# A change to a kernel

A Trainium2 kernel in raw Bass. Each change is traced through the code before it is run; then its result is given, and at the end why.

## The inputs

From the reference program:

~~~python
kernel_name = 'mk_audio_tower_d1_tok_audfeat256_r4_8f0d27'
~~~

The reference program's inputs, by name, type and shape:

~~~text
x: float32 [64, 1, 10240]
L0_tok_conv0_w: float32 [128, 1, 10]
L0_tok_conv0_b: float32 [128]
L0_tok_conv1_w: float32 [128, 128, 8]
L0_tok_conv1_b: float32 [128]
L0_tok_conv2_w: float32 [128, 128, 4]
L0_tok_conv2_b: float32 [128]
L0_tok_conv3_w: float32 [128, 128, 4]
L0_tok_conv3_b: float32 [128]
L0_tok_n0_w: float32 [128]
L0_tok_n0_b: float32 [128]
L0_tok_n1_w: float32 [128]
L0_tok_n1_b: float32 [128]
L0_tok_n2_w: float32 [128]
L0_tok_n2_b: float32 [128]
L0_tok_n3_w: float32 [128]
L0_tok_n3_b: float32 [128]
L0_tok_n4_w: float32 [128]
L0_tok_n4_b: float32 [128]
L0_tok_mlp_w1: float32 [128, 512]
L0_tok_mlp_b1: float32 [512]
L0_tok_mlp_w2: float32 [512, 512]
L0_tok_mlp_b2: float32 [512]
L0_tok_mlp_w3: float32 [512, 1]
L0_tok_mlp_b3: float32 [1]
L0_attn_Q: float32 [8, 32, 64]
L0_attn_K: float32 [8, 32, 64]
L0_attn_VO: float32 [8, 64, 64]
L0_ffn_hl_w: float32 [4, 16, 64]
L0_ffn_hl_b: float32 [4, 16]
L0_ffn_wq: float32 [4, 4, 16, 16]
L0_ffn_wk: float32 [4, 16, 16]
L0_ffn_wv: float32 [4, 16, 16]
L0_ffn_gate_w: float32 [4, 4, 64]
L0_ffn_gate_b: float32 [4, 4]
L0_ffn_ln_g: float32 [16]
L0_ffn_ln_b: float32 [16]
L0_ffn_fc1_w: float32 [16, 16]
L0_ffn_fc1_b: float32 [16]
L0_ffn_fc2_w: float32 [16, 16]
L0_ffn_fc2_b: float32 [16]
L0_ffn_fnorm_g: float32 [16]
L0_ffn_fnorm_b: float32 [16]
L0_ffn_fgate_w: float32 [4, 64]
~~~

## The kernel

This version passes the check below. Parts that the changes do not touch are left out, as marked.

~~~python
from contextlib import ExitStack
import numpy as np
import concourse.bass as bass
from concourse import mybir
F32 = mybir.dt.float32
BF16 = mybir.dt.bfloat16
F32R = mybir.dt.float32r
ALU = mybir.AluOpType
ACT = mybir.ActivationFunctionType
AX = mybir.AxisListType
P = 128
B = 64
C = 128
BANK = 512
# ... lines 15 to 19 left out
T = L3
TN = T // 2
DMLP = 512
G = 4
NGRP = B // G
WIN = K0 + 1
WROWS = 16
JW = P // WROWS
NQ = JW // 2
# ... lines 29 to 34 left out
def mark(eng, sem):
    eng.sem_inc(sem, 1)
# ... lines 37 to 57 left out
def size(entries):
    return sum(int(np.prod(shape)) for _, _, shape in entries)
class Weights:
    def __init__(self, area, sem):
        self.place = {}
        for entries, at in ((MLP_KEPT, 0), (MLP_RAW, size(MLP_KEPT)), (LATER, size(MLP_KEPT))):
            for name, parts, shape in entries:
                n = int(np.prod(shape))
                v = area[0:parts, at:at + n]
                self.place[name] = v.rearrange("p (a b) -> p a b", b=shape[1]) if len(shape) == 2 else v
                at += n
# ... lines 69 to 71 left out
    def load(self, eng, d, entries, signal):
        for name, _, _ in entries:
# ... lines 74 to 83 left out
def conv_phase(nc, sem, d, wts, feat, spare):
    with ExitStack() as ph:
        def tmp(name, shape, dt=F32):
            return ph.enter_context(nc.sbuf_tensor("cv_" + name, shape, dt))
        HI, LO = 0, 1
        PASSES = ((HI, HI), (HI, LO), (LO, HI))
# ... lines 90 to 97 left out
        rows = tmp("rows", [P, NX * JW, WROWS])
        w0 = tmp("w0", [P, C])
        n0bw = tmp("n0bw", [P, C])
        w0f = tmp("w0f", [P, 2, C])
        w0s = tmp("w0s", [P, 2, 2, C], F32R)
        w0T = tmp("w0T", [C, P])
        n0w = tmp("n0w", [P, C])
        wmask = tmp("wmask", [P, P])
        rowsel = tmp("rowsel", [P, JW])
# ... lines 107 to 114 stand in the diff
        taps = {"c1": K1, "c2": K2, "c3": K3}
        w = feat[:, 0:(K1 + K2 + K3) * C].rearrange("p (k c) -> p k c", c=C)
        ws = tmp("ws", [P, 2, K1 + K2 + K3, C], F32R)
        first_tap = {"c1": 0, "c2": K1, "c3": K1 + K2}
        wmean = tmp("wmean", [P, 1 + K1 + K2 + K3])
        cols = tmp("cols", [P, 9])
        bc = tmp("bc", [P, 3])
        h0 = [tmp(f"h0_{i}", [P, 2, R0, M], F32R) for i in range(2)]
        h1 = tmp("h1", [P, 2, G, R1_, M], F32R)
# ... lines 124 to 139 stand in the diff
        s_pprep = sem("s_pprep")
        s_a0 = sem("s_a0")
        s_hi0 = sem("s_hi0")
        s_a0free = sem("s_a0free")
        s_halo0 = sem("s_halo0")
        s_z, s_zused = sem("s_z"), sem("s_zused")
        s_v = sem("s_v")
        s_sdx, s_rcx = sem("s_sdx"), sem("s_rcx")
        s_rows, s_tr = sem("s_rows"), sem("s_tr")
# ... lines 149 to 156 stand in the diff
        TILES = [("c1", 0), ("c2", 1), ("c1", 1), ("c3", 0), ("c1", 2), ("c2", 0), ("c1", 3)]
        SLOTS = len(TILES)
        COL = {"c1": (3, 4), "c2": (5, 6), "c3": (7, 8)}
        BIAS = {"c1": 0, "c2": 1, "c3": 2}
        def slots(i):
            if isinstance(i, int) and i == NGRP:
                return [(0, "c2", 1), (1, "c3", 0)]
            return [(t, k, a) for t, (k, a) in enumerate(TILES)
                    if not (isinstance(i, int) and i == 0 and (k, a) in (("c2", 1), ("c3", 0)))]
        def n_of(i, t):
            if isinstance(i, int) and i == 0:
                return {0: 1, 2: 2, 4: 3, 5: 4, 6: 5}[t]
            if isinstance(i, int) and i == NGRP:
                return SLOTS * NGRP - 1 + t
            return i * SLOTS + (t - 1)
        def n12_of(i, t):
            if isinstance(i, int) and i == 0:
                return n_of(i, t)
            if isinstance(i, int) and i == NGRP:
                return (SLOTS - 1) * NGRP
            return i * (SLOTS - 1) + (t - (1 if t >= 3 else 0))
        def bank_of(i, u, t):
            if isinstance(i, int):
                return (n_of(i, t) - 1) % 2
            return (u + t) % 2
        def prev(i, t):
            at = [x[0] for x in slots(i)].index(t)
            if at > 0:
                return (i,) + slots(i)[at - 1]
            if isinstance(i, int) and i == 0:
                return None
            return (i - 1, SLOTS - 1) + TILES[-1]
        def set_at(i, t):
            if TILES[t][0] != "c1":
                return None
            s = TILES[t][1] + 1
            if s == G and isinstance(i, int) and i == NGRP - 1:
                return None
            return i * G + s, s % 2, s == G
        def first_after(i, t, at):
            return t == min(x[0] for x in slots(i) if x[0] >= at)
        def ahead(i):
            return not isinstance(i, int) or i + 2 < NGRP
        def iterations(eng, body):
            body(0, 0)
            body(1, 1)
            with eng.Fori(1, NGRP // 2 - 1) as pair:
                for u in range(2):
                    body(pair * 2 + u, u)
            body(NGRP - 2, 0)
            body(NGRP - 1, 1)
        def part_of(kind, part, which):
            if kind == "c1":
                return h1[:, which, part, PAD2:PAD2 + S2 * S3, :]
# ... lines 211 to 222 left out
        def _(sp):
            sp.dma_start(xw[0][:, :], d["x"][:, 0, :]).then_inc(s_x, 16)
            for t, n in ((w0, "w0"), (wmask, "wmask"), (ident, "ident"), (cols, "cols"), (n0bw, "n0bw"),
# ... lines 226 to 233 left out
            with sp.Fori(0, NGRP // 2 - 1) as pair:
                for u in range(2):
                    sp.wait_ge(s_split, pair * 2 + (u + 1))
                    mark(sp, s_spmark)
# ... lines 238 to 240 left out
        def _(pool):
            def edges0(m, buf):
                pool.wait_ge(s_a0free, (m + 1) * NQ)
                mark(pool, s_poolmark)
                h, e = h0[buf], R0 - PAD1
                pool.tensor_copy(h[:, :, 0:PAD1, 1:M], h[:, :, e - PAD1:e, 0:M - 1]).then_inc(s_halo0, 1)
                pool.tensor_copy(h[:, :, e:R0, 0:M - 1], h[:, :, PAD1:2 * PAD1, 1:M]).then_inc(s_halo0, 1)
                for to, at in ((0, 4), (1, 3)):
                    pool.tensor_copy(h[:, :, to, 0:1], h[:, :, at, 0:1]).then_inc(s_halo0, 1)
                for to, at in ((e, e - 2), (e + 1, e - 3)):
                    pool.tensor_copy(h[:, :, to, M - 1:M], h[:, :, at, M - 1:M]).then_inc(s_halo0, 1)
            def edges(i, t, kind, part):
                pool.wait_ge(s_lo, n12_of(i, t))
                mark(pool, s_poolmark)
                if kind == "c1":
                    v, e = h1[:, :, part, :, :].unsqueeze(2), R1_ - 1
                else:
                    v, e = h2[:, :, 2 * part:2 * part + 2, :, :], R2 - 1
# ... lines 259 to 262 left out
            def spread(g):
                pool.wait_ge(s_rcx, g + 1)
                if not isinstance(g, int) or g > 0:
                    pool.wait_ge(s_tr, g)
                mark(pool, s_poolmark)
                pool.tensor_copy(rows[:, :, 0:WROWS - 1], rcx[:, :].unsqueeze(2).broadcast_to((P, NX * JW, WROWS - 1))).then_inc(s_rows, 1)
            def split(g, u):
                pool.wait_ge(s_xn, g + 1)
                if not isinstance(g, int) or g >= 2:
                    pool.wait_ge(s_a0, (g - 1) * (G * NQ))
                mark(pool, s_poolmark)
                pool.tensor_copy(xs[u][:, HI, :], xw[u][:, :]).then_inc(s_xhi, 1)
# ... lines 275 to 299 stand in the diff
            pe.transpose(pa[:, 0, 0:P], w0[:, :], ident[:, :]).then_inc(s_pprep, 1)
            pe.wait_ge(s_prep, 4)
            pe.matmul(pa[:, 1, 0:P], w0T[:, :], w0T[:, :], start=True, stop=True).then_inc(s_pprep, 1)
            pe.matmul(pa[:, 2, 0:3], onesm[:, :], cols[:, 0:3], start=True, stop=True).then_inc(s_pprep, 1)
            def stat_z(g, u, sets):
                pe.wait_ge(s_x, (g + 1) * 16)
                if sets is not None:
                    pe.wait_ge(s_a0free, sets)
                for hf in range(2):
# ... lines 309 to 317 left out
            def stat_t(g, sets):
# ... lines 319 to 321 left out
                mark(pe, s_pemark)
                for x in range(NX):
                    m = pe.transpose(pa[:, x // NT, (x % NT) * P:(x % NT + 1) * P],
                                     rows[:, x * JW:(x + 1) * JW, :].rearrange("p j r -> p (j r)"), ident[:, :])
                m.then_inc(s_tr, 1)
            def conv0(m, gp, s):
                x = xs[gp][:, :, s * CH0:(s + 1) * CH0]
                if not isinstance(m, int) or m > 0:
                    pe.wait_ge(s_a0free, m * NQ)
                for j in range(2):
                    for k, (a, b) in enumerate(PASSES):
                        for q in range(NQ):
                            rows_q = slice(q * 2 * WROWS, (q + 1) * 2 * WROWS)
                            mm = pe.matmul(pa[:, q, :].rearrange("p (b j m) -> p j b m", b=2, m=M)[:, j, :, :], w0s[rows_q, a, j, :],
                                           x[rows_q, b, :].rearrange("p (b m) -> p b m", m=M), start=(k == 0), stop=(k == 2))
                            if (j, k) == (1, 2):
# ... lines 338 to 354 stand in the diff
                if kind == "c1":
                    pe.wait_ge(s_halo0, (i * G + (part + 1)) * 6)
                    src = [h0[part % 2][:, :, k:k + S1 * (S2 * S3 - 1) + 1:S1, :] for k in range(K1)]
                elif kind == "c2":
                    pe.wait_ge(s_halo, (n12_of(i, 2) if part == 0 else n12_of(i - 1, 6)) * 4)
                    src = [h1[:, :, 2 * part:2 * part + 2, k:k + S2 * (S3 - 1) + 1:S2, :] for k in range(K2)]
                else:
                    pe.wait_ge(s_halo, ((SLOTS - 1) * NGRP if isinstance(i, int) and i == NGRP else n12_of(i, 1)) * 4)
                    src = [h2[:, :, :, k, :] for k in range(K3)]
                total = len(PASSES) * taps[kind]
# ... lines 365 to 377 stand in the diff
                    if s:
                        m, _, nxt = s
                        if nxt:
                            pe.wait_ge(s_split, i + 2)
                        if ahead(i) and part == 1:
                            pe.wait_ge(s_zused, i + 3)
                        if ahead(i) and part == 2:
                            pe.wait_ge(s_sdx, i + 3)
# ... lines 386 to 394 stand in the diff
                        stat_v(i + 2, (i * G + 3) * NQ)
                    if ahead(i) and (kind, part) == ("c1", 2):
                        stat_t(i + 2, (i * G + 4) * NQ)
            pe.wait_ge(s_prep, 5)
            for g in range(2):
                stat_z(g, g, None)
                stat_v(g, None)
                pe.wait_ge(s_sdx, g + 1)
                stat_t(g, None)
                pe.wait_ge(s_xn, g + 1)
            pe.wait_ge(s_w0prep, 4)
            pe.wait_ge(s_split, 1)
            conv0(0, 0, 0)
# ... lines 408 to 421 stand in the diff
                act.wait_ge(s_v, g + 1)
# ... lines 423 to 442 stand in the diff
                act.wait_ge(s_yn, n)
                act.activation(part_of(kind, part, HI), shaped(kind, yn[b][:, :]), ACT.Relu,
                               bias=cols[:, COL[kind][1]:COL[kind][1] + 1]).then_inc(s_relu, 1)
            def body(i, u):
                for t, kind, part in slots(i):
                    n, b = n_of(i, t), bank_of(i, u, t)
                    before = prev(i, t)
# ... lines 450 to 458 stand in the diff
                    if before and kind != "c1":
                        relu(*before, n - 1, 1 - b)
            act.wait_ge(s_w0, 8 * 16)
            act.wait_ge(s_prep, 1)
            deviation_x(0)
            deviation_x(1)
            take0(0, 0)
# ... lines 466 to 475 stand in the diff
            def prep(ins, sem=s_prep):
# ... lines 477 to 484 stand in the diff
            prep(dve.tensor_reduce(wmean[:, 0:1], w0[:, :], AX.X, ALU.add))
            prep(dve.tensor_scalar(wmean[:, 0:1], wmean[:, 0:1], 1.0 / C, None, ALU.mult))
            prep(dve.tensor_scalar(w0[:, :], w0[:, :], wmean[:, 0:1], None, ALU.subtract))
            dve.wait_ge(s_pprep, 1)
            prep(dve.tensor_copy(w0T[:, :], pa[:, 0, 0:P]))
            dve.wait_ge(s_pprep, 3)
            dve.tensor_tensor(gram[:, :], pa[:, 1, 0:P], wmask[:, :], ALU.mult)
            dve.tensor_scalar(selv[:, :], rowsel[:, :], 1.0 / (C - 1), None, ALU.mult)
            dve.tensor_tensor(bc[:, :], cols[:, 0:3], pa[:, 2, 0:3], ALU.subtract)
            prep(dve.tensor_tensor(w0[:, :], w0[:, :], n0w[:, :], ALU.mult))
            def products(g, u):
# ... lines 496 to 498 left out
                dve.tensor_tensor(prod[:, :].rearrange("p (a n) -> p a n", a=2), pa[:, 0:2, :],
                                  xw[u][:, :].rearrange("p (a n) -> p a n", a=2), ALU.mult).then_inc(s_zused, 1)
            def inverse_x(g):
                dve.wait_ge(s_sdx, g + 1)
                if not isinstance(g, int) or g > 0:
                    dve.wait_ge(s_rows, g)
                dve.reciprocal(rcx[:, :], sdx[:, :]).then_inc(s_rcx, 1)
            def normalise_x(g, u):
# ... lines 507 to 544 stand in the diff
                                  ALU.subtract).then_inc(s_lo, 1)
            def windows(i, u, t):
                if ahead(i) and first_after(i, t, 1):
                    products(i + 2, u)
                if ahead(i) and first_after(i, t, 3):
                    inverse_x(i + 2)
                if ahead(i) and t == 5:
                    normalise_x(i + 2, u)
            def body(i, u):
                for t, kind, part in slots(i):
# ... lines 555 to 569 stand in the diff
            inverse_x(0)
            prep(dve.tensor_tensor(w0[:, :], w0[:, :], n0bw[:, :], ALU.add), s_w0prep)
            prep(dve.tensor_tensor(w0f[:, :, :], w0[:, :].unsqueeze(1).broadcast_to((P, 2, C)),
                                   parity[:, :].unsqueeze(2).broadcast_to((P, 2, C)), ALU.mult), s_w0prep)
            prep(dve.tensor_copy(w0s[:, HI, :, :], w0f[:, :, :]), s_w0prep)
            prep(dve.tensor_tensor(w0s[:, LO, :, :], w0f[:, :, :], w0s[:, HI, :, :].bitcast(F32), ALU.subtract), s_w0prep)
            normalise_x(0, 0)
            products(1, 1)
            inverse_x(1)
            normalise_x(1, 1)
            dve.wait_ge(s_wts, 3 * 16)
            m = wmean[:, 1:]
            prep(dve.tensor_reduce(m, w[:, :, :], AX.X, ALU.add), s_wprep)
            prep(dve.tensor_scalar(m, m, 1.0 / C, None, ALU.mult), s_wprep)
            prep(dve.tensor_tensor(w[:, :, :], w[:, :, :], m.unsqueeze(2).broadcast_to((P, K1 + K2 + K3, C)), ALU.subtract), s_wprep)
            dve.tensor_copy(ws[:, HI, :, :], w[:, :, :]).then_inc(s_whi, 1)
            dve.wait_ge(s_whi, 1)
            prep(dve.tensor_tensor(ws[:, LO, :, :], w[:, :, :], ws[:, HI, :, :].bitcast(F32), ALU.subtract), s_wprep)
            take0(0, 0)
# ... lines 589 to 599 stand in the diff
    HI, LO = 0, 1
    PASSES = ((HI, HI), (HI, LO), (LO, HI))
    DM = DMLP
    KT = DM // P
    NT = B * T // BANK
    BT = BANK // T
    with ExitStack() as ph:
        def tmp(name, shape, dt=F32):
            return ph.enter_context(nc.sbuf_tensor("ml_" + name, shape, dt))
# ... lines 609 to 616 left out
        ones = tmp("ones", [P, 1])
        p1 = ph.enter_context(nc.psum_tensor("ml_p1", [P, 2, BANK], F32))
        p2 = ph.enter_context(nc.psum_tensor("ml_p2", [P, KT, BANK], F32))
        p3 = ph.enter_context(nc.psum_tensor("ml_p3", [P, B], F32))
# ... lines 621 to 629 left out
        def _(sp):
# ... lines 631 to 633 left out
        def _(pe):
            wts.wait_mlp(pe)
            pe.wait_ge(s_ws, 2)
            def body(it, r, has):
                c = it * 2 + r
                if has(0):
                    for m in range(KT):
# ... lines 641 to 643 left out
                        for i, (a, b) in enumerate(PASSES):
                            m1 = pe.matmul(p1[:, m % 2, :], w1s[:, a, m * P:(m + 1) * P], fs[r % 2][:, b, :], start=(i == 0), stop=(i == 2))
                        m1.then_inc(s_m1, 1)
                if has(2):
                    pe.wait_ge(s_acc, (c - 1) * KT)
                    for q in range(BT):
                        col = (c - 2) * BT + q
                        out = p3[:, col:col + 1] if isinstance(col, int) else p3[:, bass.ds(col, 1)]
                        m3 = pe.matmul(out, acc[r % 2][:, q * T:(q + 1) * T], ones[:, :], start=True, stop=True)
# ... lines 653 to 664 left out
        def _(act):
            wts.wait_mlp(act)
            def body(it, r, has):
                c = it * 2 + r
                for m in range(KT):
                    if has(0):
                        act.wait_ge(s_m1, c * KT + (m + 1))
                        ge(act, s_zs, (c - 1) * KT + (m + 1))
                        act.activation(z1[:, m, :], p1[:, m % 2, :], ACT.Gelu, bias=b12[:, 0, m:m + 1]).then_inc(s_g1, 1)
                for m in range(KT):
                    if has(1):
# ... lines 676 to 678 left out
                        act.activation(z2[1 - r % 2][:, m, :], p2[:, m, :], ACT.Gelu, bias=b12[:, 1, m:m + 1]).then_inc(s_g2, 1)
            steps(act, NT, 2, 2, body)
            act.wait_ge(s_m3, NT)
            act.activation(imp[:, :], p3[:, :], ACT.Sigmoid, bias=b3[:, 0:1]).then_inc(s_sig, 1)
        @block.vector
        def _(dve):
# ... lines 685 to 691 left out
            def body(it, r, has):
# ... lines 693 to 699 left out
                for m in range(KT):
                    if has(2):
                        dve.wait_ge(s_g2, (c - 2) * KT + (m + 1))
                        if m == 0:
                            ge(dve, s_m3, c - 3)
                            dve.tensor_scalar(acc[r % 2][:, :], z2[r % 2][:, m, :], w3[:, m:m + 1], None, ALU.mult).then_inc(s_acc, 1)
                        else:
                            dve.wait_ge(s_acc, (c - 2) * KT + m)
                            dve.scalar_tensor_tensor(acc[r % 2][:, :], z2[r % 2][:, m, :], w3[:, m:m + 1], acc[r % 2][:, :],
                                                     ALU.mult, ALU.add).then_inc(s_acc, 1)
# ... lines 710 to 718 left out
def pool_phase(nc, sem, wts, feat, imp, tok):
    NB = BANK // TN
    NT = B // NB
    with ExitStack() as ph:
        def tmp(name, shape, dt=F32):
            return ph.enter_context(nc.sbuf_tensor("po_" + name, shape, dt))
        ident, upto, before, centre, iota, gb = (wts[n] for n in ("ident", "upto", "before", "centre", "iota", "n4"))
        one = tmp("one", [P, P])
        epsc = tmp("epsc", [P, 1])
# ... lines 728 to 731 left out
        XB = BANK // P
        vcol = tmp("vcol", [P, 1])
        sd, rc = tmp("sd", [P, XB]), tmp("rc", [P, XB])
        diag = tmp("diag", [P, XB, P])
        fin = [tmp(f"fin{i}", [P, NB * T]) for i in range(2)]
        fT = [tmp(f"fT{i}", [P, NB * T]) for i in range(2)]
        pooled, cen, sq, yn = ([tmp(f"{n}{i}", [P, BANK]) for i in range(2)] for n in ("pooled", "cen", "sq", "yn"))
        pt = ph.enter_context(nc.psum_tensor("po_pt", [P, NB * T], F32))
        pp = ph.enter_context(nc.psum_tensor("po_pp", [P, BANK], F32))
        py = ph.enter_context(nc.psum_tensor("po_py", [P, 2, BANK], F32))
        pv = ph.enter_context(nc.psum_tensor("po_pv", [P, XB], F32))
        pr = ph.enter_context(nc.psum_tensor("po_pr", [P, BANK], F32))
# ... lines 744 to 746 left out
        s_var, s_dev, s_rec, s_norm, s_relu = (sem("po_" + n) for n in ("var", "dev", "rec", "norm", "relu"))
        s_cev = sem("po_cev")
        s_x, s_share, s_wm, s_diag, s_sp = (sem("po_" + n) for n in ("x", "share", "wm", "diag", "sp"))
        block = ph.enter_context(nc.Block())
        @block.gpsimd
        def _(pool):
            wts.wait(pool)
            pool.wait_ge(s_rec, 1)
            for j in range(NT):
                if j >= 2:
                    pool.wait_ge(s_pool, j - 1)
                for a in range(2):
                    ge(pool, s_wm, j)
                    pool.tensor_tensor(share[a][:, :, :], cs[:, a, j * NB:(j + 1) * NB].unsqueeze(2).broadcast_to((P, NB, TN)),
                                       iota[:, 0:TN].unsqueeze(1).broadcast_to((P, NB, TN)), ALU.subtract).then_inc(s_x, 1)
# ... lines 762 to 769 left out
        def _(pe):
            wts.wait(pe)
            pe.wait_ge(s_imp, 1)
            pe.matmul(pr[:, 0:B], one[:, :], imp[:, :], start=True, stop=True).then_inc(s_sum, 1)
            pe.wait_ge(s_imp, 3)
            pe.matmul(pp[:, 0:B], upto[:, :], imp[:, :], start=True, stop=True)
            pe.matmul(pp[:, B:2 * B], before[:, :], imp[:, :], start=True, stop=True).then_inc(s_sum, 1)
            def body(it, r, has):
                j = it * 2 + r
                if has(4):
                    pe.wait_ge(s_diag, j - 3)
                    ge(pe, s_norm, j - 4)
                    pe.matmul(pr[:, :], one[:, :], diag[:, :, :].rearrange("p x c -> p (x c)"), start=True, stop=True).then_inc(s_sp, 1)
                if has(3):
# ... lines 784 to 787 left out
                    m.then_inc(s_var, 1)
# ... lines 789 to 808 left out
        def _(act):
            wts.wait(act)
            def body(it, r, has):
# ... lines 812 to 817 left out
                if has(3):
                    act.wait_ge(s_var, j - 2)
                    ge(act, s_diag, j - 3)
                    act.activation(sd[:, :], pv[:, :], ACT.Sqrt, bias=epsc[:, 0:1]).then_inc(s_dev, 1)
# ... lines 822 to 827 left out
                if has(2):
                    act.wait_ge(s_cen, j - 1)
                    ge(act, s_var, j - 3)
                    act.activation(sq[r][:, :], py[:, r, :], ACT.Square).then_inc(s_sq, 1)
# ... lines 832 to 834 left out
        def _(dve):
# ... lines 836 to 840 left out
            dve.reciprocal(rsum[:, :], pr[:, 0:B]).then_inc(s_imp, 1)
            dve.wait_ge(s_imp, 2)
            dve.scalar_tensor_tensor(imp[:, :], imp[:, :], float(TN), rsum[:, :], ALU.mult, ALU.mult).then_inc(s_imp, 1)
# ... lines 844 to 847 left out
            def body(it, r, has):
# ... lines 849 to 853 left out
                if has(4):
# ... lines 855 to 857 left out
                    dve.tensor_tensor(yn[r][:, :], cen[r][:, :], pr[:, :], ALU.mult).then_inc(s_norm, 1)
                if has(3):
                    dve.wait_ge(s_dev, j - 2)
                    dve.reciprocal(rc[:, :], sd[:, :]).then_inc(s_rec, 1)
                    dve.wait_ge(s_rec, j - 1)
                    ge(dve, s_sp, j - 3)
                    dve.tensor_tensor(diag[:, :, :], ident.unsqueeze(1).broadcast_to((P, XB, P)),
                                      rc[:, :].unsqueeze(2).broadcast_to((P, XB, P)), ALU.mult).then_inc(s_diag, 1)
# ... lines 866 to 874 left out
def layernorm(dve, act, s_v, s_a, count, x, out, work, stat, groups, width, eps):
# ... lines 876 to 878 left out
    def vector():
        dve.tensor_reduce(stat[:, 0, 0:groups], xv, AX.X, ALU.add).then_inc(s_v, 1)
        dve.wait_ge(s_v, count + 1)
        dve.tensor_scalar(stat[:, 0, 0:groups], stat[:, 0, 0:groups], 1.0 / width, None, ALU.mult).then_inc(s_v, 1)
# ... lines 883 to 887 left out
        dve.reciprocal(stat[:, 1, 0:groups], stat[:, 1, 0:groups]).then_inc(s_v, 1)
        dve.wait_ge(s_v, count + 5)
        return dve.tensor_tensor(ov, ov, bc(stat[:, 1, 0:groups]), ALU.mult)
    def scalar():
# ... lines 892 to 894 left out
        act.activation(stat[:, 1, 0:groups], stat[:, 1, 0:groups], ACT.Sqrt, bias=eps, scale=1.0 / width).then_inc(s_a, 1)
    return vector, scalar
D = TN
H1, R1 = 8, 32
NH, NE, DH = 4, 4, 16
def norm_phase(nc, sem, name, tok, xn):
    with ExitStack() as ph:
        work = ph.enter_context(nc.sbuf_tensor(name + "_work", [P, B, D], F32))
        stat = ph.enter_context(nc.sbuf_tensor(name + "_stat", [P, 2, B], F32))
        epsc = ph.enter_context(nc.sbuf_tensor(name + "_eps", [P, 1], F32))
# ... lines 905 to 908 left out
        def _(dve):
# ... lines 910 to 914 left out
        def _(act):
            a()
def attn_phase(nc, sem, wts, xn, tok):
    GB = BANK // P
    NG = B // GB
    HB = P // R1
# ... lines 921 to 923 left out
    with ExitStack() as ph:
        def tmp(name, shape, dt=F32):
            return ph.enter_context(nc.sbuf_tensor("at_" + name, shape, dt))
        def bank(name, shape):
            return ph.enter_context(nc.psum_tensor("at_" + name, shape, F32))
        ident, wqk, vo = wts["ident"], wts["wqk"], wts["vo"]
# ... lines 930 to 945 left out
        s_pemark, s_poolmark = sem("at_pemark"), sem("at_poolmark")
        s_s, s_max, s_sub, s_exp, s_t, s_ev = (sem("at_" + n) for n in ("s", "max", "sub", "exp", "t", "ev"))
        s_pv, s_rs, s_ctx, s_ct, s_cev, s_pr, s_add = (sem("at_" + n) for n in ("pv", "rs", "ctx", "ct", "cev", "pr", "add"))
        PIECES = {(0, 1): 0, (1, 0): 1, (1, 1): 2, (2, 1): 3, (3, 0): 4}
        block = ph.enter_context(nc.Block())
        def before(it, r, slot):
# ... lines 952 to 961 left out
        def _(pool):
# ... lines 963 to 968 left out
        def _(pe):
# ... lines 970 to 983 left out
            def body(it, r, has):
                j, g, b4, gp = it * 8 + r, it * 2 + r // GB, r % GB, r // GB
                cols = slice(b4 * P, b4 * P + P)
                for hg in range(HG):
# ... lines 988 to 999 left out
                    if hg == 0 and has(3):
                        pe.wait_ge(s_ctx, j - 2)
                        pe.wait_ge(s_qev, before(it, r, 0))
# ... lines 1003 to 1005 left out
                    if hg == 0 and has(2):
# ... lines 1007 to 1010 left out
                        for h in range(H1):
                            at = (h % HB) * (D + 1)
# ... lines 1013 to 1026 left out
        def _(act):
# ... lines 1028 to 1067 left out
        def _(dve):
            for i in range(2):
                dve.memset(kT[i][:, :, :, :], 0.0).then_inc(s_zero, 1)
            def body(it, r, has):
                j = it * 8 + r
                for hg in range(HG):
# ... lines 1074 to 1082 left out
                    if hg == 0 and has(2):
# ... lines 1084 to 1086 left out
                        dve.reciprocal(q, o[:, :, :, D:D + 1].rearrange("p h i e -> p h (i e)")).then_inc(s_rs, 1)
                        dve.wait_ge(s_rs, j - 1)
                        ge(dve, s_ct, j - 3)
                        dve.tensor_tensor(cx[r % 2][:, :, :].rearrange("p (h i) e -> p h i e", h=HG), o[:, :, :, 0:D],
                                          q.unsqueeze(3).broadcast_to((P, HG, HB, D)), ALU.mult).then_inc(s_ctx, 1)
# ... lines 1092 to 1097 left out
def mix_phase(nc, sem, wts, xn, sxs, fx):
# ... lines 1099 to 1106 left out
    with ExitStack() as ph:
        def tmp(name, shape, dt=F32):
            return ph.enter_context(nc.sbuf_tensor("mx_" + name, shape, dt))
        def bank(name, shape):
            return ph.enter_context(nc.psum_tensor("mx_" + name, shape, F32))
        ident, causal, hlw, hlbc, hlb = (wts[n] for n in ("ident", "causal", "hlw", "hlb_col", "hlb"))
# ... lines 1113 to 1136 left out
        resid, epsc, zero = tmp("resid", [P, D]), tmp("epsc", [P, 1]), tmp("zero", [P, 1])
# ... lines 1138 to 1143 left out
        s_prep, s_xs, s_q, s_qev = (sem("mx_" + n) for n in ("prep", "xs", "q", "qev"))
        s_s, s_max, s_sub, s_exp, s_t, s_ev = (sem("mx_" + n) for n in ("s", "max", "sub", "exp", "t", "ev"))
        s_sv, s_sx, s_svev, s_pv, s_rs, s_raw, s_om = (sem("mx_" + n) for n in ("sv", "sx", "svev", "pv", "rs", "raw", "om"))
        s_pemark, s_poolmark = sem("mx_pemark"), sem("mx_poolmark")
# ... lines 1148 to 1154 left out
        def before(it, r, slot):
# ... lines 1156 to 1167 left out
        def _(pool):
# ... lines 1169 to 1179 left out
        def _(pe):
# ... lines 1181 to 1199 left out
            def body(it, r, has):
                j, g, b4, gp = it * 8 + r, it * 2 + r // GB, r % GB, r // GB
                cols = slice(b4 * P, b4 * P + P)
                for e in range(NE):
# ... lines 1204 to 1218 left out
                    if e == 0 and has(2):
# ... lines 1220 to 1223 left out
                        for h in range(NH * NE):
                            at = h * (DH + 1)
# ... lines 1226 to 1228 left out
                    if e == 0 and has(0):
                        pe.wait_ge(s_qev, before(it, r, 0))
                        ge(pe, s_gev, j - 3)
                        pe.matmul(pM[:, 0:D], xT[gp][:, cols], hlw[:, :], start=True, stop=True)
                        pe.matmul(pM[:, D:2 * D], sxT[gp][:, cols], wv[:, :], start=True, stop=True).then_inc(s_sv, 1)
# ... lines 1234 to 1240 left out
                    if e == 1 and has(3):
# ... lines 1242 to 1244 left out
                        pe.wait_ge(s_qev, before(it, r, 1))
# ... lines 1246 to 1254 left out
        def _(act):
            wts.wait(act)
            def take(g, k, gp):
# ... lines 1258 to 1260 left out
                elif k == 1:
                    act.activation(sxT[gp][:, :], pM[0:D, :], ACT.Identity, bias=hlbc[:, 0:1]).then_inc(s_qev, 1)
# ... lines 1263 to 1278 left out
            def mixture(it, r, has, e):
                if not has(2 * GB + r % GB):
                    return
                at, g, gp = (r % GB, e), it * 2 + r // GB - 2, r // GB
# ... lines 1283 to 1288 left out
                if at == (3, 0):
                    act.wait_ge(s_c, g * LINKS + 12)
                    act.activation(istd[:, :], istd[:, :], ACT.Sqrt, bias=epsc[:, 0:1], scale=1.0 / DH).then_inc(s_std, 1)
# ... lines 1292 to 1311 left out
        def _(dve):
# ... lines 1313 to 1316 left out
            dve.tensor_copy(causalb[:, :, :], causal[:, :].unsqueeze(1).broadcast_to((P, NH, P))).then_inc(s_prep, 1)
            dve.memset(zero[:, :], 0.0).then_inc(s_prep, 1)
            dve.wait_ge(s_prep, 2)
            for i in range(2):
                for part in range(2):
                    dve.tensor_copy(kT[i][part][:, :, :].rearrange("p n t -> p (n t)"), zero[:, 0:1].broadcast_to((P, NH * BANK))).then_inc(s_zero, 1)
            dve.memset(epsc[:, :], 1e-8)
            def take(g, k, gp):
# ... lines 1325 to 1327 left out
                if k != KP:
                    dve.scalar_tensor_tensor(qT[gp][:, WHICH[k], :], qhi[:, :].bitcast(F32), lorow[:, 0:1], pM[:, :],
                                             ALU.mult, ALU.add).then_inc(s_qev, 1)
# ... lines 1331 to 1338 left out
            def mixture(it, r, has, e):
                if not has(2 * GB + r % GB):
                    return
                at, g, gp = (r % GB, e), it * 2 + r // GB - 2, r // GB
# ... lines 1343 to 1385 left out
            def body(it, r, has):
                j = it * 8 + r
                for e in range(NE):
# ... lines 1389 to 1396 left out
                    if e == 0 and has(2):
                        dve.wait_ge(s_pv, j - 1)
                        o = pO[:, 0:NH * NE * (DH + 1)].rearrange("p (h e) -> p h e", h=NH * NE)
                        dve.reciprocal(rs[:, :], o[:, :, DH:DH + 1].rearrange("p h e -> p (h e)")).then_inc(s_rs, 1)
                        dve.wait_ge(s_rs, j - 1)
                        dve.tensor_tensor(raw[:, :, :], o[:, :, 0:DH], rs[:, :].unsqueeze(2).broadcast_to((P, NH * NE, DH)), ALU.mult).then_inc(s_raw, 1)
                        dve.wait_ge(s_raw, j - 1)
                        ge(dve, s_gt, j - 9)
                        dve.tensor_tensor(om[(r - 2) // GB % 2][:, (r - 2) % GB, :].rearrange("p (n e d) -> p n e d", n=NH, e=NE), raw[:, :, :].rearrange("p (n e) d -> p n e d", n=NH),
                                          msk[r % 2][:, :, :].unsqueeze(2).broadcast_to((P, NH, NE, DH)), ALU.mult).then_inc(s_om, 1)
# ... lines 1407 to 1429 left out
def token_phase(nc, sem, name, wts, src, out, two, dram=None):
    GB = BANK // P
    NT = B // GB
    WO = D if two else NH
    with ExitStack() as ph:
        def tmp(n, shape):
            return ph.enter_context(nc.sbuf_tensor(name + n, shape, F32))
        def bank(n, shape):
            return ph.enter_context(nc.psum_tensor(name + n, shape, F32))
        ident, wa, ba, wb = wts["ident"], wts["fc1"], wts["fc1b"], wts["fc2" if two else "fgate"]
# ... lines 1440 to 1448 left out
        s_xs, s_t, s_fT, s_msk, s_h, s_hr, s_hT, s_y, s_out = (
            sem(name + n) for n in ("xs", "t", "fTs", "msks", "h", "hrs", "hTs", "y", "out"))
        block = ph.enter_context(nc.Block())
        s_pemark, s_poolmark = sem(name + "pemark"), sem(name + "poolmark")
# ... lines 1453 to 1457 left out
        if not two:
            @block.sync
            def _(sp):
# ... lines 1461 to 1464 left out
                sp.wait_ge(s_dma, 16 * NT)
        @block.gpsimd
        def _(pool):
            def body(it, r, has):
                j = it * 2 + r
                if has(0):
# ... lines 1471 to 1473 left out
                    part = src[:, v:v + GB, :] if isinstance(v, int) else src[:, bass.ds(v, GB), :]
                    pool.tensor_copy(xs[r][:, :].rearrange("p (b n) -> p b n", b=GB), part).then_inc(s_xs, 1)
            steps(pool, NT, DEEP, 2, body)
        @block.tensor
        def _(pe):
            wts.wait(pe)
            def body(it, r, has):
# ... lines 1481 to 1493 left out
                if has(LAG):
# ... lines 1495 to 1500 left out
                    m.then_inc(s_y, 1)
            steps(pe, NT, DEEP, 2, body)
        @block.scalar
        def _(act):
            wts.wait(act)
            def body(it, r, has):
# ... lines 1507 to 1515 left out
                if two and has(1):
                    act.wait_ge(s_h, j)
                    ge(act, s_hT, j - 2)
                    act.activation(hr[1 - r][:, :], pH[:, 1 - r, :], ACT.Relu, bias=ba[:, 0:1]).then_inc(s_hr, 1)
# ... lines 1520 to 1524 left out
        def _(dve):
            wts.wait(dve)
            def body(it, r, has):
# ... lines 1528 to 1532 left out
                if two and has(1):
# ... lines 1534 to 1536 left out
                    dve.tensor_tensor(hT[1 - r][:, :], hr[1 - r][:, :], msk[1 - r][:, :], ALU.mult).then_inc(s_hT, 1)
                def at(t, lag):
# ... lines 1539 to 1543 left out
                if two and has(2):
                    dve.wait_ge(s_y, j - 1)
# ... lines 1546 to 1548 left out
                    dve.tensor_tensor(h, pY[:, r, 0:GB * WO].rearrange("p (b n) -> p b n", b=GB),
                                      bb.unsqueeze(1).broadcast_to((P, GB, WO)), ALU.add).then_inc(s_out, 1)
# ... lines 1551 to 1557 left out
                if not two and has(1):
                    dve.wait_ge(s_y, j)
# ... lines 1560 to 1563 left out
                    dve.tensor_tensor(lg[1 - r][:, :, :], y, top[:, :].unsqueeze(2).broadcast_to((P, GB, NH)), ALU.subtract).then_inc(s_out, 1)
# ... lines 1565 to 1575 left out
def hidden_phase(nc, sem, wts, hx):
    GR = B * NH
    with ExitStack() as ph:
        def tmp(name, shape):
            return ph.enter_context(nc.sbuf_tensor("hi_" + name, shape, F32))
        epsc = tmp("eps", [P, 1])
# ... lines 1582 to 1589 left out
        def _(act):
# ... lines 1591 to 1594 left out
            act.activation(istd[:, :], istd[:, :], ACT.Sqrt, bias=epsc[:, 0:1], scale=1.0 / DH).then_inc(s_a, 1)
        @block.vector
        def _(dve):
            wts.wait(dve)
            dve.memset(epsc[:, :], 1e-8).then_inc(s_c, 1)
# ... lines 1600 to 1604 left out
            dve.reciprocal(istd[:, :], istd[:, :]).then_inc(s_c, 1)
            dve.wait_ge(s_c, 4)
            dve.tensor_tensor(hv, hv, istd[:, :].unsqueeze(2).broadcast_to((P, GR, DH)), ALU.mult).then_inc(s_c, 1)
# ... lines 1608 to 1612 left out
def ffn_all(nc, sem, wts, tok, out):
    with ExitStack() as ph:
        def buf(name, shape):
            return ph.enter_context(nc.sbuf_tensor("f_" + name, shape, F32))
# ... lines 1617 to 1709 left out
def audio_tower(nc, d, out):
    with ExitStack() as ctx:
        marks = {}
        def sem(name):
            for engine in ("pemark", "poolmark", "spmark"):
                if name.endswith(engine):
                    if engine not in marks:
                        marks[engine] = ctx.enter_context(nc.semaphore(engine))
                    return marks[engine]
            return ctx.enter_context(nc.semaphore(name))
# ... lines 1720 to 1746 left out
~~~

## The check

Each version is built for the chip and then run in the instruction-level simulator with its race detector on. The run must end, and the outputs must be finite and agree with the reference within bounds. A version can fail by a data race, a semaphore race, a deadlock, NaN or inf, wrong values, a read of memory that it has not written, or a refusal by the build. The simulator fills memory that was never written with NaN and refuses most reads of bytes that still belong to an earlier tile. The race detector takes semaphore waits and drains, with what follows from them, as order. Queue order serves between TensorE's matmuls and transposes, except in the row-tile case below; on another engine it does not order a compute instruction's write after an earlier compute instruction's read, whatever the distance. It also counts as data races, when nothing orders them, two engines on one PSUM bank and 32-partition quadrant, reads included; two matmuls from different row tiles of one tiling mode into one bank and quadrant; and two Pool instructions in which different Q7 cores both read or both write the same 16 partitions, the cores being counted from each operand's start partition. A wait on an engine's compute instruction covers its earlier compute instructions. Most reads of SBUF or PSUM bytes last written under another tensor's name are refused, padding included.

## Change 1, to the kernel above

~~~diff
--- before.py
+++ after.py
@@ -107,8 +107,7 @@
         parity = tmp("parity", [P, 2])
         gram = tmp("gram", [P, P])
         selv = tmp("selv", [P, JW])
-        vcol = tmp("vcol", [P, 1])
-        ones = tmp("ones", [P, P])
+        onesv = tmp("onesv", [P, P])
         onesm = tmp("onesm", [P, P])
         ident = tmp("ident", [P, P])
         epsc = tmp("epsc", [P, 1])
@@ -124,16 +123,11 @@
         h2 = tmp("h2", [P, 2, G, R2, M], F32R)
         y, sq, yn = ([spare[:, (2 * k + i) * BANK:(2 * k + i + 1) * BANK] for i in range(2)] for k in range(3))
         NT = BANK // P
-        sd = tmp("sd", [P, NT])
-        rc = tmp("rc", [P, NT])
-        rch = tmp("rch", [P, NT], F32R)
-        rcl = tmp("rcl", [P, NT])
-        diag = spare[:, 6 * BANK:7 * BANK].rearrange("p (x c) -> p x c", c=P)
+        mhalf = tmp("mhalf", [P, 1])
         act3 = spare[:, 7 * BANK:8 * BANK]
         pa = ph.enter_context(nc.psum_tensor("pa", [P, NQ, BANK], F32))
         pc = ph.enter_context(nc.psum_tensor("pc", [P, 2, BANK], F32))
-        pv = ph.enter_context(nc.psum_tensor("pv", [P, NT], F32))
-        pr = ph.enter_context(nc.psum_tensor("pr", [P, BANK], F32))
+        pv = ph.enter_context(nc.psum_tensor("pv", [P, 2, BANK], F32))
         s_w0, s_wts, s_x = sem("s_w0"), sem("s_wts"), sem("s_x")
         s_prep = sem("s_prep")
         s_w0prep, s_wprep, s_whi = sem("s_w0prep"), sem("s_wprep"), sem("s_whi")
@@ -149,8 +143,8 @@
         s_xn = sem("s_xn")
         s_split, s_xhi = sem("s_split"), sem("s_xhi")
         s_tile, s_y, s_sq, s_var = sem("s_tile"), sem("s_y"), sem("s_sq"), sem("s_var")
-        s_rch, s_rcl, s_ones = sem("s_rch"), sem("s_rcl"), sem("s_ones")
-        s_sd, s_rc, s_diag, s_bc, s_yn = sem("s_sd"), sem("s_rc"), sem("s_diag"), sem("s_bc"), sem("s_yn")
+        s_half = sem("s_half")
+        s_sd, s_rc, s_yn = sem("s_sd"), sem("s_rc"), sem("s_yn")
         s_relu, s_act, s_lo = sem("s_relu"), sem("s_act"), sem("s_lo")
         s_halo = sem("s_halo")
         s_poolmark, s_pemark, s_spmark = sem("s_poolmark"), sem("s_pemark"), sem("s_spmark")
@@ -275,25 +269,37 @@
                 pool.wait_ge(s_xhi, g + 1)
                 mark(pool, s_poolmark)
                 pool.tensor_tensor(xs[u][:, LO, :], xw[u][:, :], xs[u][:, HI, :].bitcast(F32), ALU.subtract).then_inc(s_split, 1)
+            def inverse(n, b):
+                pool.wait_ge(s_sd, n)
+                mark(pool, s_poolmark)
+                pool.tensor_tensor(sq[b][:, :], sq[b][:, :], mhalf[:, 0:1].broadcast_to((P, BANK)), ALU.pow).then_inc(s_rc, 1)
             def body(i, u):
                 for t, kind, part in slots(i):
+                    n, b = n_of(i, t), bank_of(i, u, t)
+                    before = prev(i, t)
+                    if before:
+                        inverse(n - 1, 1 - b)
                     if set_at(i, t):
                         edges0(set_at(i, t)[0], set_at(i, t)[1])
-                    before = prev(i, t)
+                    if ahead(i) and t == 6:
+                        split(i + 2, u)
                     if before and before[2] != "c3":
                         edges(*before)
                     if ahead(i) and first_after(i, t, 3):
                         spread(i + 2)
-                if ahead(i):
-                    split(i + 2, u)
+            pool.wait_ge(s_half, 1)
             pool.memset(rows[:, :, WROWS - 1:WROWS], 1.0)
             for g in range(2):
                 spread(g)
                 split(g, g)
             edges0(0, 0)
             iterations(pool, body)
+            n = n_of(NGRP, 0)
+            inverse(n - 1, n % 2)
             edges(*prev(NGRP, 0))
+            inverse(n, (n - 1) % 2)
             edges(*prev(NGRP, 1))
+            inverse(n + 1, n % 2)
         @block.tensor
         def _(pe):
             pe.wait_ge(s_prep, 3)
@@ -338,17 +344,10 @@
                                 mm.then_inc(s_a0, 1)
             def var(n, b):
                 pe.wait_ge(s_sq, n)
-                if not isinstance(n, int) or n > 1:
-                    pe.wait_ge(s_sd, n - 1)
-                for x in range(NT):
-                    m = pe.matmul(pv[:, x:x + 1], sq[b][:, x * P:(x + 1) * P], vcol[:, :], start=True, stop=True)
-                m.then_inc(s_var, 1)
-            def spread(n):
-                pe.wait_ge(s_diag, n)
-                if not isinstance(n, int) or n > 1:
-                    pe.wait_ge(s_yn, n - 1)
-                pe.matmul(pr[:, :], ones[:, :], diag[:, :, :].rearrange("p x c -> p (x c)"), start=True, stop=True).then_inc(s_bc, 1)
-            def tile(i, u, t, kind, part, var_at=None, spread_at=None):
+                if not isinstance(n, int) or n > 2:
+                    pe.wait_ge(s_sd, n - 2)
+                pe.matmul(pv[:, b, :], onesv[:, :], sq[b][:, :], start=True, stop=True).then_inc(s_var, 1)
+            def tile(i, u, t, kind, part, var_at):
                 n, b = n_of(i, t), bank_of(i, u, t)
                 if not isinstance(n, int) or n > 2:
                     pe.wait_ge(s_y, n - 2)
@@ -365,13 +364,9 @@
                 for at in range(total):
                     if at == var_at and prev(i, t):
                         var(n - 1, 1 - b)
-                    if at == spread_at and prev(i, t):
-                        spread(n - 1)
                     (a, c), k = PASSES[at // taps[kind]], at % taps[kind]
                     m = pe.matmul(pc[:, b, :], ws[:, a, first_tap[kind] + k, :], src[k][:, c], start=(at == 0), stop=(at == total - 1))
                 m.then_inc(s_tile, 1)
-                if spread_at == total:
-                    spread(n - 1)
             def body(i, u):
                 for t, kind, part in slots(i):
                     s = set_at(i, t)
@@ -386,9 +381,7 @@
                         if ahead(i) and part == 3:
                             pe.wait_ge(s_xn, i + 3)
                         conv0(m, 1 - u if nxt else u, 0 if nxt else part + 1)
-                    total = len(PASSES) * taps[kind]
-                    var_at, spread_at = (0, 13) if s else (5, 12)
-                    tile(i, u, t, kind, part, var_at, spread_at)
+                    tile(i, u, t, kind, part, 0 if s else 5)
                     if ahead(i) and (kind, part) == ("c1", 0):
                         stat_z(i + 2, u, (i * G + 2) * NQ)
                     if ahead(i) and (kind, part) == ("c1", 1):
@@ -408,14 +401,9 @@
             pe.wait_ge(s_wprep, 4)
             iterations(pe, body)
             n = n_of(NGRP, 0)
-            var(n - 1, n % 2)
-            spread(n - 1)
-            tile(NGRP, 0, 0, "c2", 1)
-            var(n, (n - 1) % 2)
-            spread(n)
-            tile(NGRP, 0, 1, "c3", 0)
+            tile(NGRP, 0, 0, "c2", 1, 0)
+            tile(NGRP, 0, 1, "c3", 0, 0)
             var(n + 1, n % 2)
-            spread(n + 1)
         @block.scalar
         def _(act):
             def deviation_x(g):
@@ -423,20 +411,18 @@
                 if not isinstance(g, int) or g > 0:
                     act.wait_ge(s_rcx, g)
                 act.activation(sdx[:, :], pa[:, 0, 0:NX * JW], ACT.Sqrt, bias=epsc[:, 0:1]).then_inc(s_sdx, 1)
-            def take0(m, buf):
-                for q in range(NQ):
+            def take0(m, buf, qs=range(NQ)):
+                for q in qs:
                     act.wait_ge(s_a0, m * NQ + (q + 1))
                     act.activation(phases0(buf, HI, q), windows0(q), ACT.Relu).then_inc(s_hi0, 1)
             def square(n, b, kind):
                 act.wait_ge(s_tile, n)
                 if not isinstance(n, int) or n > 2:
-                    act.wait_ge(s_var, n - 2)
+                    act.wait_ge(s_yn, n - 2)
                 act.activation(sq[b][:, :], pc[:, b, :], ACT.Square, bias=bc[:, BIAS[kind]:BIAS[kind] + 1]).then_inc(s_sq, 1)
-            def deviation(n):
+            def deviation(n, b):
                 act.wait_ge(s_var, n)
-                if not isinstance(n, int) or n > 1:
-                    act.wait_ge(s_rc, n - 1)
-                act.activation(sd[:, :], pv[:, :], ACT.Sqrt, bias=epsc[:, 0:1]).then_inc(s_sd, 1)
+                act.activation(sq[b][:, :], pv[:, b, :], ACT.Identity, bias=epsc[:, 0:1]).then_inc(s_sd, 1)
             def relu(i, t, kind, part, n, b):
                 if kind == "c3":
                     return
@@ -450,9 +436,11 @@
                     if ahead(i) and first_after(i, t, 3):
                         deviation_x(i + 2)
                     if set_at(i, t):
-                        take0(set_at(i, t)[0], set_at(i, t)[1])
+                        take0(set_at(i, t)[0], set_at(i, t)[1], range(0, 2))
                     if before:
-                        deviation(n - 1)
+                        deviation(n - 1, 1 - b)
+                    if set_at(i, t):
+                        take0(set_at(i, t)[0], set_at(i, t)[1], range(2, NQ))
                     if before and kind == "c1":
                         relu(*before, n - 1, 1 - b)
                     square(n, b, kind)
@@ -466,10 +454,10 @@
             iterations(act, body)
             for t, kind, part in slots(NGRP):
                 n, b = n_of(NGRP, t), bank_of(NGRP, 0, t)
-                deviation(n - 1)
+                deviation(n - 1, 1 - b)
                 relu(*prev(NGRP, t), n - 1, 1 - b)
                 square(n, b, kind)
-            deviation(n)
+            deviation(n, b)
         @block.vector
         def _(dve):
             done = {}
@@ -477,8 +465,8 @@
                 ins.then_inc(sem, 1)
                 done[sem.name] = done.get(sem.name, 0) + 1
                 dve.wait_ge(sem, done[sem.name])
-            prep(dve.memset(ones[:, :], 1.0), s_ones)
-            dve.memset(vcol[:, :], 1.0 / (C - 1))
+            dve.memset(mhalf[:, :], -0.5).then_inc(s_half, 1)
+            dve.memset(onesv[:, :], 1.0 / (C - 1))
             dve.memset(onesm[:, :], 1.0 / C)
             dve.memset(epsc[:, :], EPS)
             dve.wait_ge(s_w0, 8 * 16)
@@ -507,38 +495,36 @@
                 dve.wait_ge(s_tr, g + 1)
                 x = xw[u][:, :].rearrange("p (a n) -> p a n", a=2)
                 dve.tensor_tensor(x, pa[:, 0:2, :], x, ALU.mult).then_inc(s_xn, 1)
-            def take0(m, buf):
-                for q in range(NQ):
+            def take0(m, buf, qs=range(NQ)):
+                for q in qs:
                     dve.wait_ge(s_hi0, m * NQ + (q + 1))
                     dve.scalar_tensor_tensor(phases0(buf, LO, q), windows0(q), 0.0, phases0(buf, HI, q).bitcast(F32),
                                              ALU.max, ALU.subtract).then_inc(s_a0free, 1)
-            def inverse(n):
-                dve.wait_ge(s_sd, n)
-                dve.reciprocal(rc[:, :], sd[:, :]).then_inc(s_rc, 1)
-                dve.wait_ge(s_rc, n)
-                blocks = (P, NT, P)
-                dve.tensor_tensor(diag[:, :, :], ident[:, :].unsqueeze(1).broadcast_to(blocks),
-                                  rc[:, :].unsqueeze(2).broadcast_to(blocks), ALU.mult).then_inc(s_diag, 1)
             def centre(n, b, kind):
                 dve.wait_ge(s_sq, n)
                 dve.tensor_scalar(y[b][:, :], pc[:, b, :], bc[:, BIAS[kind]:BIAS[kind] + 1], None, ALU.add).then_inc(s_y, 1)
             def normalise(i, t, kind, part, n, b):
-                dve.wait_ge(s_bc, n)
+                dve.wait_ge(s_rc, n)
+                dve.wait_ge(s_y, n)
                 two = prev(i, t) and prev(*prev(i, t)[:2])
                 if two:
                     dve.wait_ge(s_relu, n12_of(two[0], two[1]))
                 g = COL[kind][0]
-                dve.scalar_tensor_tensor(yn[b][:, :], y[b][:, :], cols[:, g:g + 1], pr[:, :], ALU.mult,
+                dve.scalar_tensor_tensor(yn[b][:, :], y[b][:, :], cols[:, g:g + 1], sq[b][:, :], ALU.mult,
                                          ALU.mult).then_inc(s_yn, 1)
-            def finish(i, t, kind, part, n, b):
+            def finish(i, t, kind, part, n, b, between=None):
                 dve.wait_ge(s_yn, n)
                 bias = cols[:, COL[kind][1]:COL[kind][1] + 1]
                 if kind == "c3":
                     dst = feat[:, (i - 1) * G * T:i * G * T] if isinstance(i, int) else feat[:, bass.ds((i - 1) * (G * T), G * T)]
                     dve.tensor_scalar(dst, yn[b][:, :], bias, 0.0, ALU.add, ALU.max)
+                    if between:
+                        take0(*between)
                     return
                 ge(dve, s_lo, n12_of(i, t) - 1)
                 dve.tensor_scalar(act3[:, :], yn[b][:, :], bias, 0.0, ALU.add, ALU.max).then_inc(s_act, 1)
+                if between:
+                    take0(*between)
                 dve.wait_ge(s_act, n12_of(i, t))
                 dve.wait_ge(s_relu, n12_of(i, t))
                 dve.tensor_tensor(part_of(kind, part, LO), shaped(kind, act3[:, :]), part_of(kind, part, HI).bitcast(F32),
@@ -555,15 +541,16 @@
                     n, b = n_of(i, t), bank_of(i, u, t)
                     before = prev(i, t)
                     windows(i, u, t)
+                    late = None
                     if set_at(i, t):
-                        take0(set_at(i, t)[0], set_at(i, t)[1])
-                    if before:
-                        inverse(n - 1)
+                        m, buf, _ = set_at(i, t)
+                        take0(m, buf, range(0, 3) if before else range(NQ))
+                        late = (m, buf, range(3, NQ))
                     if kind != "c1":
                         centre(n, b, kind)
                     if before:
                         normalise(*before, n - 1, 1 - b)
-                        finish(*before, n - 1, 1 - b)
+                        finish(*before, n - 1, 1 - b, late)
                     if kind == "c1":
                         centre(n, b, kind)
             products(0, 0)
@@ -589,11 +576,9 @@
             iterations(dve, body)
             for t, kind, part in slots(NGRP):
                 n, b = n_of(NGRP, t), bank_of(NGRP, 0, t)
-                inverse(n - 1)
                 normalise(*prev(NGRP, t), n - 1, 1 - b)
                 finish(*prev(NGRP, t), n - 1, 1 - b)
                 centre(n, b, kind)
-            inverse(n)
             normalise(NGRP, t, kind, part, n, b)
             finish(NGRP, t, kind, part, n, b)
 def mlp_phase(nc, sem, d, wts, feat, imp):
~~~

### Trace

1. Hunks in order.
   - Allocations: `ones`, `vcol`, `sd`, `rc`, `rch`, `rcl`, `diag` go. `onesv` [128,128] and `mhalf` [128,1] arrive. `pv` grows to [P,2,512]; `pr` goes.
   - Semaphores: `s_rch`, `s_rcl`, `s_ones`, `s_diag`, `s_bc` go; `s_half` arrives.
   - Pool: `inverse` raises `sq[b]` to -0.5 in place; `split` moves into slot 6; three inverses are added at the end.
   - PE: `var` becomes one matmul into `pv[:, b, :]`; `spread` goes; `tile` requires `var_at`; the epilogue loses its explicit `var` calls before the tiles.
   - ACT: `take0` is split 2+2, `square` waits `s_yn`, `deviation` writes `sq[b]` by Identity.
   - DVE: memsets change, `inverse` goes, `normalise` reads `sq[b]` after `s_rc` and `s_y`, and `finish` takes a late piece of `take0`.

2. PSUM space. JW = 128/16 = 8, so NQ = 4. `pa` takes 4 banks, `pc` 2, `pv` 2: 8 of 8. The old set was 4+2+1+1. `pv[:, b, :]` is 512 fp32, exactly one bank, the most one matmul may write. SBUF changes by little: `ones` becomes `onesv` at the same size.

3. Ownership of `sq[b]` for tile n. `square` writes it; PE reads it after `pe.wait_ge(s_sq, n)`; ACT overwrites it after `act.wait_ge(s_var, n)`; Pool rewrites it after `pool.wait_ge(s_sd, n)`; DVE reads it after `dve.wait_ge(s_rc, n)`. The next writer is `square(n+2)`, behind `act.wait_ge(s_yn, n)`. Every link has a wait.

4. `pv` bank b: `var(n)` waits `s_sd` n-2, so the ACT read of the same bank has ended. `deviation(n)` waits `s_var` n. The other bank is free for the other parity, so no two engines meet in one bank.

5. First writes. `mhalf` is set by DVE with `s_half`, and Pool waits `s_half` 1 before anything in the printed tail. `onesv` has no increment of its own, but PE begins with `pe.wait_ge(s_prep, 3)`, a later DVE increment that covers it. `epsc` reaches ACT the same way through `s_prep` 1. The Pool operands are all in SBUF, as the Trainium skill's bar on GpSimd and PSUM demands; whether `pow` is accepted there the Trainium skill does not say.

6. `y[b]`: the removed `inverse` carried DVE waits that ordered `centre(n)` before `normalise(n)`. The new `dve.wait_ge(s_y, n)` replaces them. `yn[b]`: the wait on `s_act`, or for c3 the next tile's `s_yn` wait, orders the earlier read before the rewrite.

7. Split `take0`. Does ACT's `deviation(n-1)` between pieces block something PE needs first? PE issues the whole `conv0` before `tile`, and `var(n-1)` sits in that tile at step 0. A c1 tile of part p waits `s_halo0` for set i*G+p, produced by Pool in the preceding c1 slot, behind only an older `inverse`. At the 6 to 0 boundary, Pool's slot 6 asks `inverse(n6-1)`, whose `var` was in slot 6's own tile. The fourth `a0free` for that set follows `s_yn` n6-1, also available. The steady loop has no cycle here. For i = 0, t = 0, `before` is None and DVE takes all four pieces.

8. Halo waits inside `tile`. The order in the function is `s_y` wait, then the kind's source wait, then `total`, then the loop holding `if at == var_at and prev(i, t): var(n - 1, 1 - b)`. So `var(n-1)` is issued only after the source wait passes. Does any tile's source wait depend on tile n-1 itself?
   - Slot 1 (c2, part 1) waits `n12_of(i - 1, 6)`; its predecessor is slot 0. Slot 6's `var` was issued in slot 0.
   - Slot 3 (c3) waits `n12_of(i, 1)`; its predecessor is slot 2.
   - Slot 5 (c2, part 0) waits `n12_of(i, 2)`; its predecessor is slot 4.
   
   Each loop case leaves one tile between.

9. The epilogue. NGRP = 64/4 = 16 and `n = n_of(16, 0)` = 7*16-1+0 = 111. The predecessor is `prev(16, 0)` = (15, 6, "c1", 3), number 15*7+5 = 110. The old text ran `var(n - 1, n % 2)` and `spread(n - 1)` before `tile(NGRP, 0, 0, "c2", 1)`. The new text calls `tile(NGRP, 0, 0, "c2", 1, 0)` straight away.
   That tile waits `pe.wait_ge(s_halo, ... n12_of(i - 1, 6)) * 4)`: n12_of(15, 6) = 15*6+5 = 95, so 380. `var(110, ...)` comes only after this wait.

10. Can `s_halo` reach 380 without `var(110)`? Each numbered c1 or c2 tile is counted for 4 by these waits; the lines that increment are left out, but the passing constants use 4 per tile. In body 15, Pool's last `edges` is for slot 5, number 94, giving 376. The 95th is `edges(*prev(NGRP, 0))` in Pool's epilogue. Before it stands `inverse(n - 1, n % 2)`, waiting `s_sd` 110. ACT's `deviation(110, ...)` waits `s_var` 110. Only PE's `var(110)` raises that, and PE stands at `s_halo` 380.
   Even apart from Pool's order, `edges` waits `s_lo` 95, which needs `normalise(110)` and thus `s_rc` 110. The circle is closed: PE → Pool → ACT → PE.

11. Is `var(110)` issued elsewhere? Body 15 slot 6 issues `var(109)`. The trailing `var(n + 1, n % 2)` is number 112. So no. The following `tile(NGRP, 0, 1, "c3", 0, 0)` has the same fault: it waits 96*4 = 384, the halo of tile 111, before `var(111)`.

12. Weighing. Data paths for `sq`, `pv`, `y` and `yn` are ordered, and the steady loop drains. The epilogue cycle depends on no timing: PE stops at 380 with the count at 376 on every schedule. A build refusal of the `pow` operand remains a small possibility that would come sooner. The forecast is a hang at the end of the convolution phase.

Verdict before the run: it deadlocks (chance of passing: 3 in 100).

### Result

The version deadlocked.

~~~text
DeadlockException: Deadlock detected!
simulate(): machine quiescent with 7 timeline(s) still parked — deadlock:
  Core 0: PE waits for PL, PL waits for ACT, ACT waits for PE.
  The program has branches, so an instruction said to be still to come may never run.
  Core 0: PE is stuck at I-2695 (EventSemaphore, just before kernel.py:349): s_halo (Sem135) is 376 and must be >= 380. PL I-799 (TensorCopy, kernel.py:253) would add 1, but comes 3 instructions after I-795, where PL is stuck; 7 more instructions would add to it.
  Core 0: PL is stuck at I-795 (EventSemaphore, just before kernel.py:275): s_sd (Sem129) is 109 and must be >= 110. ACT I-3360 (Activation, kernel.py:425) would add 1, but ACT is stuck at it; 2 more instructions would add to it.
  Core 0: ACT is stuck at I-3360 (Activation, kernel.py:425): s_var (Sem127) is 109 and must be >= 110. PE I-2696 (Matmult, kernel.py:349) would add 1, but comes 1 instruction after I-2695, where PE is stuck; 2 more instructions would add to it.
  Core 0: SP is stuck at I-4340 (EventSemaphore, just before kernel.py:79): barrier_Pool_Activation_PE_DVE_SP_release (Sem97) is 0 and must be >= 1. PL I-4343 (EventSemaphore) would add 4, but comes 19 instructions after I-795, where PL is stuck; 9 more instructions would add to it.
  Core 0: DVE is stuck at I-4300 (EventSemaphore, just before kernel.py:513): s_rc (Sem130) is 109 and must be >= 110. PL I-796 (TensorTensor, kernel.py:275) would add 1, but comes 1 instruction after I-795, where PL is stuck; 2 more instructions would add to it.
~~~

## Trying a fix

Steps 9 to 11 found this: PE waits for `s_halo` 380 at 376 before `var(110)`, while PL waits for `s_sd` 110 and ACT for `s_var` 110. A repair must issue the variances of tiles 110 and 111 before the halo waits of 380 and 384.

~~~diff
--- before.py
+++ after.py
@@ -402,6 +402,8 @@
             iterations(pe, body)
             n = n_of(NGRP, 0)
-            tile(NGRP, 0, 0, "c2", 1, 0)
-            tile(NGRP, 0, 1, "c3", 0, 0)
+            var(n - 1, n % 2)
+            tile(NGRP, 0, 0, "c2", 1, None)
+            var(n, (n - 1) % 2)
+            tile(NGRP, 0, 1, "c3", 0, None)
             var(n + 1, n % 2)
         @block.scalar
~~~

With `var(110, 1)` and `var(111, 0)` ahead of the two tiles, each deviation, power, normalisation and halo can finish before PE needs it. `None` never equals `at`, so neither variance is issued twice and `s_var` still ends at 112. Banks match the squares. The remaining risk is a numerical bound or a later race that the hang hid; the printed waits on `sq`, `pv` and `y` make that small. Chance of passing: 90 in 100.

The patched version passed the check.

The pass confirms that nothing else in the version, as simulated, fails the check; the patched version was not run on a chip. The patch cures the fault. The epilogue gives up the change's folding of these two variances into `tile`; the loop keeps it. No run tested the `var(n, (n - 1) % 2)` line alone. Issuing the variance inside `tile` before its source wait would be another place to mend.

## Why change 1 failed

The deciding rule comes from the code: a wait cannot be met by an increment that depends on a later instruction of the same queue. The kernel before the change issued `var(n - 1, n % 2)` and `spread(n - 1)` ahead of the c2 tile, and the same pair for the next tile ahead of the c3 one. A chip would hang too (not run): the Trainium skill's page on debugging hangs lists unsatisfiable semaphore waits as a cause.

The trace in hindsight. The forecast was right, and steps 9 and 10 decided it. One line is inexact: step 8 ends by saying that each loop case leaves one tile between, but slot 5 waits for slot 2 with slots 3 and 4 between in every group after the first; its conclusion is unchanged.

Step 10 took four halo increments per tile from the waits, since the incrementing lines are left out; the message fits that, with one increment and seven more still to come for tiles 110 and 111. Step 11's second fault is real in the code, but no run reached it: the failing version stopped earlier, and the patched version mends both places at once.

The doubt in steps 5 and 12 about `pow` on Pool is settled for the build and the simulator: the failing version was built and carried out 109 of these instructions, and the patched version passed with values within bounds. That pass also supports the closures of steps 3 to 8 in the simulator.

To carry over. When a producer instruction is folded into a helper that first waits, check each call, the epilogue above all, for a wait that needs that producer's own result. In the loop another tile lay between; in the epilogue the tile waited on its direct predecessor.
